# A change to a kernel

A Trainium2 kernel in raw Bass for eight cores. Each change is traced through the code before it is run; then its result is given, and at the end why.

## The inputs

The reference program's inputs, by name, type and shape, before any split over the cores:

~~~text
x: float32 [64, 256, 256]
ctx_1024: float32 [64, 120, 256]
mask_BxSxS2_bf1: bool [64, 256, 120]
g_xattn: float32 [1]
g_ffn: float32 [1]
L0_xattn_Wk: float32 [256, 256]
L0_xattn_bk: float32 [256]
L0_xattn_Wq: float32 [256, 256]
L0_xattn_bq: float32 [256]
L0_xattn_Wv: float32 [256, 256]
L0_xattn_bv: float32 [256]
L0_xattn_Wo: float32 [256, 256]
L0_xattn_bo: float32 [256]
L0_ffn_w_router: float32 [256, 16]
L0_ffn_w_fc: float32 [16, 256, 128]
L0_ffn_w_gate: float32 [16, 256, 128]
L0_ffn_w_proj: float32 [16, 128, 256]
~~~

## The kernel

This version passes the check below. Parts that the changes do not touch are left out, as marked.

~~~python
from contextlib import ExitStack
import numpy as np
import concourse.bass as bass
from concourse import mybir
F32 = mybir.dt.float32
F32R = mybir.dt.float32r
BF16 = mybir.dt.bfloat16
U8 = mybir.dt.uint8
U32 = mybir.dt.uint32
ACT = mybir.ActivationFunctionType
ALU = mybir.AluOpType
AX = mybir.AxisListType.X
CORES = 8
ROWS = 64
B, T, C, S2, H = ROWS // CORES, 256, 256, 120, 16
P = 128
HD = C // H
TT = T // P
CC = C // P
E, K, HE = 16, 2, 128
CAP = K * T // E
GB = 4
GROUPS = B // GB
QK = 4 * HD
HP = P // QK
NBLK = H // HP
SP2 = 128
MH = 8
BIG = float(2 ** 30)
EPS = 1e-5
SLOTS = E * CAP
QCH = SLOTS // P
EPC = P // CAP
LAST = B - 1
# ... lines 35 to 41 left out
        self.sem, self.names = sem, names
    def upto(self, name, n=0):
        return n * len(self.names) + self.names.index(name) + 1
def build(nc, x, ctx_in, mask, g_x, g_f, Wk, bk, Wq, bq, Wv, bv, Wo, bo, w_r, w_fc, w_gate, w_proj,
          c_ident, c_upper, c_causal, c_iota, c_first, c_shift, out):
    st = ExitStack()
    with st:
        def sb(name, shape, dt=F32):
            return st.enter_context(nc.sbuf_tensor(name, shape, dt))
        def sem(name):
            return st.enter_context(nc.semaphore(name))
        def steps(name, names):
            return Steps(sem(name), names.split())
        back_rows = sb("back_rows", [P, QCH * C])
        wo = back_rows[:, 0:CC * C].rearrange("p (c n) -> p c n", c=CC)
        wq, wkv = sb("wq", [P, 2, CC, C], F32R), sb("wkv", [P, 2, CC, 2 * C], F32R)
        wr = sb("wr", [P, CC, 2 * E])
        wg, wf = sb("wg", [P, E, CC, HE]), sb("wf", [P, E, CC, HE])
        wp = sb("wp", [P, E, C])
        biases = sb("biases", [P, QCH, C])
# ... lines 62 to 68 stand in the diff
        iota = sb("iota", [P, CAP])
        first = sb("first", [P, E])
        shift = sb("shift", [P, MH, S2], F32R)
        xin = sb("xin", [P, 2, TT, C])
        in_rows = sb("in_rows", [P, QCH * C])
        cin = in_rows[:, 0:2 * CC * S2].rearrange("p (n c k) -> p n c k", n=2, c=CC)
# ... lines 75 to 82 stand in the diff
        xnT = sb("xnT", [P, 2, CC, T], F32R)
        cT = sb("cT", [P, 2, CC, S2], F32R)
        yT = turn_rows[:, 1]
# ... lines 86 to 92 stand in the diff
        kf = in_rows[0:S2, 2 * CC * S2:2 * CC * S2 + C]
        kcat_all = sb("kcat", [P, H, 4, HD], F32R)
        kcat = kcat_all[0:S2]
        vext = sb("vext", [S2, 2, H, 2 * HD])
        rows_qy = sb("rows_qy", [P, 2, TT, C])
        qf, y = rows_qy[:, 0], rows_qy[:, 1]
        qcat = sb("qcat", [P, TT, H, 4, HD], F32R)
        qT = sb("qT", [P, NBLK, T], F32R)
        kbd = sb("kbd", [P, H, SP2], F32R)
# ... lines 102 to 105 left out
        x1 = sb("x1", [P, B, TT, C])
# ... lines 107 to 109 left out
        xn2 = sb("xn2", [P, GB, TT, C])
        small = lambda n: sb(n, [P, TT, GB, E])
        prob, eq, p2, ohs, posd = (small(n) for n in "prob eq p2 ohs posd".split())
# ... lines 113 to 126 stand in the diff
        flat_rows = lambda a, n: a[:, :, :].rearrange("p a b -> p (a b)") if n == 2 else a[:, :, :, :].rearrange("p a b c -> p (a b c)")
        chunks = lambda a: a.rearrange("p (q c) -> p q c", q=QCH)
# ... lines 129 to 146 left out
        ps = {f: [st.enter_context(nc.psum_tensor(f"ps_{f}{j}", [P, 512], F32)) for j in range(2)]
# ... lines 148 to 150 left out
        norm_bank = lambda b: ps["in"][0] if b < LAST else ps["out"][0]
# ... lines 152 to 154 left out
        ident_in, wk_in, wv_in, wq_in, bk_in, bq_in, bv_in = (sem(n) for n in "ident_in wk_in wv_in wq_in bk_in bq_in bv_in".split())
        causal_in, shift_in, gates_in, back_in, experts_in = (sem(n) for n in "causal_in shift_in gates_in back_in experts_in".split())
# ... lines 157 to 173 stand in the diff
        act_l = steps("act_l", "cT")
        act_a = steps("act_a", "xnT khi qhi0 kTa qT0a qT0b qT1a qT1b")
        pe_a = steps("pe_a", "xnT kv q kTa kTb qT0a qT0b qT1a qT1b")
        pe_b = steps("pe_b", " ".join(f"max{u}" for u in range(8)) + " shT0 shT1")
        dve_b = steps("dve_b", " ".join(f"max{u}" for u in range(8)))
# ... lines 179 to 209 left out
        staged_shift, staged_upper = work[:, 0:MH * S2], work[:, 1024:1024 + P]
# ... lines 211 to 216 left out
        CAUSAL = [(causal[:, :, :], c_causal)]
        SHIFT = [(staged_shift, c_shift)]
# ... lines 219 to 229 left out
        def _(sp):
# ... lines 231 to 240 left out
            sp.dma_start(xin[:, 0], x[0].rearrange("(t p) c -> p t c", p=P)).then_inc(x_in[0], 16)
# ... lines 242 to 245 left out
            sp.dma_start(msk[:, 0], mask[0].rearrange("(t p) k -> p t k", p=P)).then_inc(m_in[0], 16)
# ... lines 247 to 253 left out
            for m, entry in enumerate(EXPERTS):
                if m % 3 == 0:
                    sp.wait_ge(act_a.sem, act_a.upto("khi", m // 3 + 1))
# ... lines 257 to 266 left out
        def _(gp):
            def allowed(b):
                s = b % 2
# ... lines 270 to 276 stand in the diff
                nc.gpsimd.tensor_tensor(allow[:, :, :], allow[:, :, :], causal[:, :, :], ALU.mult).then_inc(gps_r.sem, 1)
            def mask_rows(b):
                s = b % 2
                gp.wait_ge(dve_r.sem, dve_r.upto("any", b))
# ... lines 281 to 295 stand in the diff
            def with_bias(b):
                s = b % 2
                gp.wait_ge(x_in[s], 16 * (b // 2 + 1))
                if b >= 2:
                    gp.wait_ge(dve_d.sem, dve_d.upto("x1", b - 2))
                nc.gpsimd.tensor_tensor(xb[:, s], xin[:, s], bob[:, :].unsqueeze(1).broadcast_to([P, TT, C]),
                                        ALU.add).then_inc(gps_x.sem, 1)
            def scale_out(b):
                gp.wait_ge(dve_d.sem, dve_d.upto("aggr", b))
                nc.gpsimd.tensor_tensor(veps2[:, :], mv2[:, :, 1], epst[:, :], ALU.add).then_inc(gps_d.sem, 1)
                gp.wait_ge(gps_d.sem, gps_d.upto("veps", b))
                nc.gpsimd.tensor_tensor(rstd2[:, :], veps2[:, :], power[:, :], ALU.pow).then_inc(gps_d.sem, 1)
            def low_half(b):
                gp.wait_ge(act_h.sem, act_h.upto("xh", b))
                nc.gpsimd.tensor_tensor(xl[:, b % GB], xn2[:, b % GB], xh[:, b % GB], ALU.subtract).then_inc(gps_h.sem, 1)
            def weigh(m):
                gp.wait_ge(dve_x.sem, dve_x.upto("take", m))
# ... lines 313 to 316 left out
            def gather(n):
                g, b, rows = n // GB, n % GB, gathered[n % ROWS_KEPT]
                gp.wait_ge(dve_t.sem, dve_t.upto("idx", g))
                gp.wait_ge(staged_out[n % STAGED], 16 * (n // STAGED + 1))
                if n >= ROWS_KEPT:
                    gp.wait_ge(dve_g.sem, dve_g.upto("fin", n - ROWS_KEPT))
                for t in range(TT):
                    for k in range(K):
                        nc.gpsimd.indirect_dma_start(rows[:, k, t, :], None, in_dram[n][:, :], bass.IndirectOffsetOnAxis(
                            ap=idx[:, g, t, k, b:b + 1], axis=0)).then_inc(rows_in[n % ROWS_KEPT], 16)
            def step(b):
# ... lines 328 to 333 stand in the diff
                    allowed(b + 2)
                if nxt:
                    with_bias(b + 1)
                if nxt2:
# ... lines 338 to 340 left out
                if nxt2:
                    mask_rows(b + 2)
# ... lines 343 to 358 stand in the diff
            nc.gpsimd.tensor_tensor(wq[:, 1], staged_q, wq[:, 0], ALU.subtract).then_inc(gps_c.sem, 1)
            mask_rows(0)
            allowed(1)
            scale_in(1)
            gp.wait_ge(act_c.sem, act_c.upto("v_hi"))
            nc.gpsimd.tensor_tensor(wkv[:, 1, :, C:2 * C], staged_v, wkv[:, 0, :, C:2 * C], ALU.subtract).then_inc(gps_c.sem, 1)
            low_context(1)
            mask_rows(1)
            gp.wait_ge(dve_c.sem, dve_c.upto("tbo"))
# ... lines 368 to 374 left out
            gp.wait_ge(pe_m.sem, pe_m.upto(f"ds{GB - 1}{CC - 1}", GROUPS - 1))
            gather(1)
            weigh(1)
            gp.wait_ge(pe_m.sem, pe_m.upto("gf3", GROUPS - 1))
            gather(2)
            weigh(2)
            gp.wait_ge(pe_m.sem, pe_m.upto("gf7", GROUPS - 1))
            gather(3)
            gp.wait_ge(pe_o.sem, pe_o.upto("pj1", GATHERED + 1))
            gather(GB)
        @block.scalar
        def _(act):
            def load(n):
                s, b = n % 2, n - 2
                act.wait_ge(gps_x.sem, gps_x.upto("xb", b))
                act.dma_start(xin[:, s], x[n].rearrange("(t p) c -> p t c", p=P)).then_inc(x_in[s], 16)
                act.wait_ge(gps_r.sem, gps_r.upto("cast", b))
                act.dma_start(msk[:, s], mask[n].rearrange("(t p) k -> p t k", p=P)).then_inc(m_in[s], 16)
# ... lines 393 to 401 left out
            def split_context(b):
                act.wait_ge(c_in[b % 2], 16 * (b // 2 + 1))
# ... lines 404 to 409 stand in the diff
                               ps["in"][0][:, :].rearrange("p (c t) -> p c t", c=CC)).then_inc(act_a.sem, 1)
            def split_k(b):
                act.wait_ge(dve_a.sem, dve_a.upto("kf", b))
                nc.scalar.copy(kcat[:, :, 0:2, :], kf[:, :].rearrange("p (h d) -> p h d", h=H).unsqueeze(2)
                               .broadcast_to([S2, H, 2, HD])).then_inc(act_a.sem, 1)
            def split_q(b):
                act.wait_ge(dve_a.sem, dve_a.upto("qf", b))
                if b == 0:
                    act.wait_ge(dve_r.sem, dve_r.upto("row", 0))
                nc.scalar.activation(qcat[:, 0, :, 0:4:2, :], qf[:, 0, :].rearrange("p (h d) -> p h d", h=H)
                                     .unsqueeze(2).broadcast_to([P, H, 2, HD]), ACT.Copy,
                                     scale=qscale[:, b % 2, 0:1]).then_inc(act_a.sem, 1)
            def shifts(b):
                for f in range(H // MH):
                    act.wait_ge(pe_b.sem, pe_b.upto(f"shT{f}", b))
                    nc.scalar.copy(shiftT[:, f, :], ps["max"][f][:, 0:T]).then_inc(act_b.sem, 1)
# ... lines 426 to 430 left out
            def turn_k(b):
                act.wait_ge(pe_a.sem, pe_a.upto("kTa", b))
                blk = ps["score"][0][:, 0:4 * S2].rearrange("p (g k) -> p g k", g=4)
                nc.scalar.copy(kbd[0:QK, 0:8:2, 0:S2], blk[0:QK])
                nc.scalar.copy(kbd[QK:P, 1:8:2, 0:S2], blk[QK:P]).then_inc(act_a.sem, 1)
            def turn_q(b, t):
                for f in range(2):
                    act.wait_ge(pe_a.sem, pe_a.upto(f"qT{t}{'ab'[f]}", b))
                    nc.scalar.copy(qT[:, 4 * f:4 * f + 4, t * P:(t + 1) * P],
                                   ps["in"][f][:, :].rearrange("p (g t) -> p g t", g=4)).then_inc(act_a.sem, 1)
# ... lines 441 to 466 left out
            def gates(g):
                for u in range(E // 2):
# ... lines 469 to 472 left out
                    nc.scalar.activation(th[:, u % 2], gate, ACT.Tanh, scale=0.5).then_inc(act_m.sem, 1)
# ... lines 474 to 488 left out
            def outputs(n):
# ... lines 490 to 492 left out
                for f in range(2):
                    act.wait_ge(pe_o.sem, pe_o.upto(f"pj{f}", n))
                    nc.scalar.copy(dst[:, 2 * f:2 * f + 2, :], ps["out"][f][:, :]
                                   .rearrange("p (q c) -> p q c", q=2)).then_inc(act_o.sem, 1)
            def step(b):
# ... lines 498 to 506 stand in the diff
                    high_half(b - 2)
                if nxt:
                    split_k(b + 1)
# ... lines 510 to 533 left out
                if nxt:
                    turn_q(b + 1, 0)
                if cur:
                    values(b, 1)
# ... lines 538 to 548 stand in the diff
            nc.scalar.copy(wkv[:, 0, :, 0:C], staged_k).then_inc(act_c.sem, 1)
            act.wait_ge(wq_in, 16)
            nc.scalar.copy(wq[:, 0], staged_q).then_inc(act_c.sem, 1)
            split_q(0)
            act.wait_ge(gps_c.sem, gps_c.upto("zeros"))
# ... lines 554 to 559 stand in the diff
            act.wait_ge(gates_in, 16 * len(GATES))
            nc.scalar.activation(tg_x[:, :], tg_x[:, :], ACT.Tanh)
            nc.scalar.activation(tg_f[:, :], tg_f[:, :], ACT.Tanh).then_inc(act_c.sem, 1)
            for b in range(B + 1):
                step(b)
            gates(0)
# ... lines 566 to 580 left out
        def _(dve):
            V = nc.vector
            heads = lambda a: a.rearrange("p (h d) -> p h d", h=H)
# ... lines 584 to 592 left out
            def normed(src, mv_, rs_, dst):
                for t in range(TT):
                    ins = V.tensor_scalar(dst[:, t, :], src[:, t, :], mv_[:, t, 0:1], rs_[:, t:t + 1],
                                          ALU.subtract, ALU.mult)
# ... lines 597 to 625 stand in the diff
                                ALU.subtract).then_inc(dve_a.sem, 1)
# ... lines 627 to 637 stand in the diff
                    dve.wait_ge(pe_first.sem, pe_first.upto("v"))
# ... lines 639 to 648 stand in the diff
                dve.wait_ge(pe_a.sem, pe_a.upto("q", b))
                V.tensor_tensor(qf[:, :, :], ps["in"][1][:, :].rearrange("p (t c) -> p t c", t=TT),
                                bqb[:, :].unsqueeze(1).broadcast_to([P, TT, C]), ALU.add).then_inc(dve_a.sem, 1)
            def split_q(b):
                dve.wait_ge(dve_r.sem, dve_r.upto("row", b))
                scale = qscale[:, b % 2, 1:2]
                dve.wait_ge(dve_a.sem, dve_a.upto("qf", b))
                V.tensor_scalar(qcat[:, 1, :, 0:4:2, :], heads(qf[:, 1, :]).unsqueeze(2).broadcast_to([P, H, 2, HD]),
                                scale, None, ALU.mult).then_inc(dve_a.sem, 1)
                for t in range(TT):
                    if t:
                        dve.wait_ge(dve_a.sem, dve_a.upto("qhi1", b))
                    else:
                        dve.wait_ge(act_a.sem, act_a.upto("qhi0", b))
# ... lines 663 to 665 left out
                    ins.then_inc(dve_a.sem, 1)
            def turn_k(b):
                dve.wait_ge(pe_a.sem, pe_a.upto("kTb", b))
                blk = ps["score"][1][:, 0:4 * S2].rearrange("p (g k) -> p g k", g=4)
                V.tensor_copy(kbd[0:QK, 8:16:2, 0:S2], blk[0:QK])
                V.tensor_copy(kbd[QK:P, 9:16:2, 0:S2], blk[QK:P]).then_inc(dve_k.sem, 1)
            def heads_normed(b):
                yh = [bank[:, :].rearrange("p (h d) -> p h d", h=H) for bank in ps["out"]]
                for t in range(TT):
                    dve.wait_ge(pe_d.sem, pe_d.upto(f"yn{t}", b))
                    V.reciprocal(rden[:, t, :], yh[t][:, :, HD]).then_inc(dve_d.sem, 1)
                for t in range(TT):
                    dve.wait_ge(dve_d.sem, dve_d.upto(f"rd{t}", b))
                    V.tensor_tensor(heads(y[:, t, :]), yh[t][:, :, 0:HD],
                                    rden[:, t, :].unsqueeze(2).broadcast_to([P, H, HD]), ALU.mult).then_inc(dve_d.sem, 1)
# ... lines 681 to 688 left out
                dve.wait_ge(dve_d.sem, dve_d.upto("aggr", b))
                dve.wait_ge(gps_d.sem, gps_d.upto("rstd", b))
                if b >= GB:
                    dve.wait_ge(gps_h.sem, gps_h.upto("xl", b - GB))
# ... lines 693 to 701 left out
            def choose_first(g):
                dve.wait_ge(dve_gl.sem, dve_gl.upto("glog", g))
                V.tensor_reduce(gm[:, :, :], glog[:, g], AX, ALU.max).then_inc(dve_t.sem, 1)
                dve.wait_ge(dve_t.sem, dve_t.upto("gm", g))
                V.tensor_tensor(glog[:, g], glog[:, g], per_e(gm), ALU.subtract).then_inc(dve_t.sem, 1)
                dve.wait_ge(dve_t.sem, dve_t.upto("sub", g))
                V.scalar_tensor_tensor(rows_of(eq[:, :, :, :]), rows_of(glog[:, g]), 0.0, early, ALU.is_equal,
                                       ALU.mult).then_inc(dve_t.sem, 1)
                dve.wait_ge(dve_t.sem, dve_t.upto("sc1", g))
                V.tensor_reduce(wm1[:, :, :], eq[:, :, :, :], AX, ALU.max).then_inc(dve_t.sem, 1)
                dve.wait_ge(dve_t.sem, dve_t.upto("wm1", g))
                V.tensor_tensor(oh[:, :, 0], eq[:, :, :, :], per_e(wm1), ALU.is_equal).then_inc(dve_t.sem, 1)
            def choose_second(g):
                dve.wait_ge(dve_t.sem, dve_t.upto("oh1", g))
                dve.wait_ge(act_t.sem, act_t.upto("gex", g))
                V.scalar_tensor_tensor(tiles_of(p2[:, :, :, :]), tiles_of(oh[:, :, 0]), -2.0, tiles_of(prob[:, :, :, :]),
                                       ALU.mult, ALU.add).then_inc(dve_t.sem, 1)
                dve.wait_ge(dve_t.sem, dve_t.upto("p2", g))
                V.tensor_reduce(m2[:, :, :], p2[:, :, :, :], AX, ALU.max).then_inc(dve_t.sem, 1)
# ... lines 721 to 723 left out
                V.tensor_tensor(rows_of(eq[:, :, :, :]), rows_of(eq[:, :, :, :]), early, ALU.mult).then_inc(dve_t.sem, 1)
                dve.wait_ge(dve_t.sem, dve_t.upto("sc2", g))
                V.tensor_reduce(wm2[:, :, :], eq[:, :, :, :], AX, ALU.max).then_inc(dve_t.sem, 1)
                dve.wait_ge(dve_t.sem, dve_t.upto("wm2", g))
                V.tensor_tensor(oh[:, :, 1], eq[:, :, :, :], per_e(wm2), ALU.is_equal).then_inc(dve_t.sem, 1)
# ... lines 729 to 734 stand in the diff
                dve.wait_ge(dve_t.sem, dve_t.upto("rk", g))
                V.tensor_tensor(posd[:, :, :, :], rk[:, :, 0], rk[:, :, 1], ALU.add).then_inc(dve_t.sem, 1)
# ... lines 737 to 741 left out
            def indices(g):
                rows = lambda a: a.rearrange("p t k b e -> p (t k b) e")
                V.tensor_tensor(rows(at[:, :, :, :, :]), rows(oh[:, :, :, :, :]),
                                base[:, :].unsqueeze(1).broadcast_to([P, TT * K * GB, E]), ALU.mult).then_inc(dve_t.sem, 1)
                flat = lambda a: a.rearrange("p t k b e -> p (t k b e)")
                dve.wait_ge(dve_t.sem, dve_t.upto("at", g))
                V.scalar_tensor_tensor(flat(at[:, :, :, :, :]), flat(rk[:, :, :, :, :]), float(CAP), flat(at[:, :, :, :, :]),
                                       ALU.min, ALU.add).then_inc(dve_t.sem, 1)
                dve.wait_ge(dve_t.sem, dve_t.upto("slot", g))
                V.tensor_reduce(isum[:, :, :, :].rearrange("p t k b -> p (t k b)"), rows(at[:, :, :, :, :]), AX,
                                ALU.add).then_inc(dve_t.sem, 1)
                dve.wait_ge(dve_t.sem, dve_t.upto("sum", g))
                V.tensor_copy(idx[:, g], isum[:, :, :, :]).then_inc(dve_t.sem, 1)
                V.tensor_scalar(wk[:, g, :, 0], gr[:, :, :], tg_f[:, 0:1], None, ALU.mult).then_inc(dve_t.sem, 1)
                V.scalar_tensor_tensor(wk[:, g, :, 1], gr[:, :, :], tg_f[:, 0:1], m2[:, :, :], ALU.mult,
                                       ALU.mult).then_inc(dve_t.sem, 1)
            def weights():
                g = GROUPS - 1
                V.tensor_tensor(ohs[:, :, :, :], oh[:, :, 0], oh[:, :, 1], ALU.add).then_inc(dve_w.sem, 1)
                V.tensor_tensor(prob[:, :, :, :], prob[:, :, :, :], per_e(gr), ALU.mult).then_inc(dve_w.sem, 1)
                dve.wait_ge(dve_w.sem, dve_w.upto("prob"))
                V.tensor_tensor(pk[:, :, :, :], prob[:, :, :, :], ohs[:, :, :, :], ALU.mult).then_inc(dve_w.sem, 1)
# ... lines 764 to 780 left out
                dve.wait_ge(gps_h.sem, gps_h.upto("xl", LAST))
# ... lines 782 to 798 left out
            def low_weights(m):
                for f in range(2):
                    dve.wait_ge(act_w.sem, act_w.upto(f"cT{f}", m))
                    hi, lo = (half[:, 2 * f:2 * f + 2, :] for half in combT[m])
                    V.tensor_tensor(lo, ps["max"][f][:, :].rearrange("p (q t) -> p q t", q=2), hi,
                                    ALU.subtract).then_inc(dve_l.sem, 1)
            def low_outputs(m):
                for f in range(2):
                    dve.wait_ge(act_o.sem, act_o.upto(f"oe{f}", GATHERED + m))
                    hi, lo = (half[:, 2 * f:2 * f + 2, :] for half in oe[m])
                    V.tensor_tensor(lo, ps["out"][f][:, :].rearrange("p (q c) -> p q c", q=2), hi,
                                    ALU.subtract).then_inc(dve_o.sem, 1)
            def add_rows(n):
                rows = gathered[n % ROWS_KEPT]
                dve.wait_ge(rows_in[n % ROWS_KEPT], 16 * TT * K * (n // ROWS_KEPT + 1))
# ... lines 814 to 820 left out
            def final(m):
                n = GATHERED + m
                dve.wait_ge(pe_c.sem, pe_c.upto("cl", m))
                V.scalar_tensor_tensor(x1[:, n], collect_banks[m][:, :].rearrange("p (t c) -> p t c", t=TT),
                                       tg_f[:, 0:1], x1[:, n], ALU.mult, ALU.add).then_inc(dve_f.sem, 1)
            def tables():
                dve.wait_ge(back_in, 16 * len(BACK))
                V.tensor_scalar(base[:, :], first[:, :], -float(CAP), float(E * CAP - 1), ALU.mult, ALU.add)
            def gated_bias():
                dve.wait_ge(gates_in, 16 * len(GATES))
# ... lines 831 to 836 stand in the diff
                    maxima(b, (0, 1))
                if nxt:
                    low_inputs(b + 1)
# ... lines 840 to 845 stand in the diff
                    heads_normed(b - 1)
                if nxt:
                    bias_k(b + 1)
                    bias_v(b + 1)
# ... lines 850 to 857 stand in the diff
                    bias_q(b + 1)
                if nxt2:
# ... lines 860 to 862 left out
                if nxt:
                    split_q(b + 1)
                if nxt2:
                    moments_in(b + 2)
                if b == LAST:
                    positions(0)
                    for e in range(2):
                        dispatch(0, e)
                if nxt:
# ... lines 872 to 879 stand in the diff
                    choose_first(0)
                if b == GB + 2:
# ... lines 882 to 900 stand in the diff
            step(B)
            dispatch(0, 2)
            dispatch(0, 3)
            slots_filled(0)
            residual(LAST)
            norm_again(LAST)
# ... lines 907 to 946 left out
        def _(pe):
            mm, tr = nc.tensor.matmul, nc.tensor.transpose
# ... lines 949 to 952 left out
            def turn_inputs(b):
                in0 = ps["in"][0]
                if b == 0:
                    pe.wait_ge(c_in[0], 16)
                    pe.wait_ge(wk_in, 16)
                    project_first(staged_k, 0).then_inc(pe_first.sem, 1)
# ... lines 959 to 965 stand in the diff
                ins.then_inc(pe_a.sem, 1)
            def keep_warm(n):
                for _ in range(n):
                    mm(ps["max"][0][:, :].rearrange("p (a b) -> p a b", b=P), ones[:, :],
                       ones[:, :].unsqueeze(1).broadcast_to([P, 4, P]), start=True, stop=True)
            THREE = ((0, 0), (1, 0), (0, 1))
            def project_kv(b):
                pe.wait_ge(gps_l.sem, gps_l.upto("cl", b - 1))
                pe.wait_ge(dve_a.sem, dve_a.upto("xl", b))
# ... lines 975 to 977 left out
                ins.then_inc(pe_a.sem, 1)
            def project_q(b, t):
                pe.wait_ge(dve_a.sem, dve_a.upto("xl", b))
                pairs = [(c, x, w) for x, w in THREE for c in range(CC)]
                for n, (c, x, w) in enumerate(pairs):
                    ins = mm(ps["in"][1][:, t * C:(t + 1) * C], xnT[:, x, c, t * P:(t + 1) * P], wq[:, w, c, :],
                             start=n == 0, stop=n == len(pairs) - 1)
                if t == TT - 1:
# ... lines 986 to 992 stand in the diff
                    for g in range(4):
                        ins = tr(ps["score"][f][:, g * S2:(g + 1) * S2].bitcast(F32R),
                                 flat(kcat[:, :, :, :])[:, (4 * f + g) * P:(4 * f + g + 1) * P], ident_r[0:S2, 0:S2])
                    ins.then_inc(pe_a.sem, 1)
            def turn_q(b, t):
                pe.wait_ge(dve_a.sem, dve_a.upto(f"qlo{t}", b))
                if b:
                    pe.wait_ge(dve_v.sem, dve_v.upto("v", b))
                for f in range(2):
                    if t:
                        pe.wait_ge(act_a.sem, act_a.upto(f"qT0{'ab'[f]}", b))
                    elif f == 0 and b >= 2:
                        pe.wait_ge(act_d.sem, act_d.upto("x2T", b - 2))
                    for g in range(4):
                        ins = tr(ps["in"][f][:, g * P:(g + 1) * P].bitcast(F32R),
                                 flat(qcat[:, t])[:, (4 * f + g) * P:(4 * f + g + 1) * P], ident_r[:, :])
# ... lines 1009 to 1015 stand in the diff
                    bank = ps["max"][u % 2]
                    if quad == 0:
                        pe.wait_ge(act_a.sem, act_a.upto(f"qT{t}b", b))
                    if u >= 2:
# ... lines 1020 to 1031 stand in the diff
                    pe.wait_ge(dve_b.sem, dve_b.upto("max7", b))
                    for t in range(TT):
                        ins = tr(ps["max"][f][:, t * P:(t + 1) * P].bitcast(F32R), shiftq[:, b % 2, t, f, :], ident_r[:, :])
                    ins.then_inc(pe_b.sem, 1)
            def scores(b, units):
                for u in units:
                    bank = score_banks[u % 4]
                    if u >= 4:
                        pe.wait_ge(act_s.sem, act_s.upto(f"e{u - 4}", b))
# ... lines 1041 to 1047 stand in the diff
                        mm(dst, kbd[:, h, 0:S2], qT[:, u, :], start=True, stop=False)
                        ins = mm(dst, shift[:, h % MH, :], shiftT[:, h // MH, :], start=False, stop=True)
                    ins.then_inc(pe_s.sem, 1)
            def values(b, f):
                for g in (2 * f, 2 * f + 1):
                    bank = ps["out"][f]
# ... lines 1054 to 1118 left out
                pe.wait_ge(gps_h.sem, gps_h.upto("xl", g * GB + b))
# ... lines 1120 to 1191 left out
            def step(b):
                prev, nxt = b >= 1, b + 1 < B
# ... lines 1194 to 1235 left out
            pe.wait_ge(act_a.sem, act_a.upto("xnT", 0))
# ... lines 1237 to 1289 left out
def _constants():
    n = np.arange(P)
    shift = np.zeros((P, MH, S2), np.float32)
# ... lines 1293 to 1322 left out
~~~

## The check

Each version is built for the chip and then run in the instruction-level simulator with its race detector on. The run must end, and the outputs must be finite and agree with the reference within bounds. A version can fail by a data race, a semaphore race, a deadlock, NaN or inf, wrong values, a read of memory that it has not written, or a refusal by the build. The simulator fills memory that was never written with NaN and refuses most reads of bytes that still belong to an earlier tile.

## Change 1, to the kernel above

~~~diff
--- before.py
+++ after.py
@@ -62,7 +62,6 @@
         bqb, bkb, bvb, bob = (biases[:, j] for j in range(QCH))
         tg_x, tg_f = sb("tg_x", [P, 1]), sb("tg_f", [P, 1])
         ident, ident_r = sb("ident", [P, P]), sb("ident_r", [P, P], F32R)
-        bigident = sb("bigident", [P, P], BF16)
         upper = sb("upper", [P, P], BF16)
         ones = sb("ones", [P, P], BF16)
         causal, allow = (back_rows[:, CC * C + j * TT * S2:CC * C + (j + 1) * TT * S2].rearrange("p (t k) -> p t k", t=TT) for j in range(2))
@@ -75,8 +74,8 @@
         msk = sb("msk", [P, 2, TT, S2], U8)
         stat = sb("stat", [P, TT, 6])
         mv = sb("mv", [P, TT, 2])
-        rstd = sb("rstd", [P, TT])
-        veps, veps2, power, epst = (sb(n, [P, TT]) for n in ("veps", "veps2", "power", "epst"))
+        rstd, less = sb("rstd", [P, TT]), sb("less", [P, TT])
+        veps, veps2, power, epst, minus = (sb(n, [P, TT]) for n in ("veps", "veps2", "power", "epst", "minus"))
         held, held_act, held_gp = sb("held", [P, 1]), sb("held_act", [P, 1]), sb("held_gp", [P, TT])
         turn_rows = sb("turn_rows", [P, K, TT, C])
         xn = turn_rows[:, 0]
@@ -86,7 +85,8 @@
         lgT = sb("lgT", [P, T])
         anyk = sb("anyk", [P, 2, TT])
         qscale = sb("qscale", [P, 2, TT])
-        maskneg = sb("maskneg", [P, 2, TT, SP2], BF16)
+        choice_rows = sb("choice_rows", [P, QCH * C])
+        masked = choice_rows[:, 0:2 * 4 * S2].rearrange("p (n h k) -> p n h k", n=2, h=4)
         shiftq = sb("shiftq", [P, 2, TT, H // MH, P], F32R)
         shiftT = sb("shiftT", [P, H // MH, T], F32R)
         xb = sb("xb", [P, 2, TT, C])
@@ -113,14 +113,14 @@
         glog = sb("glog", [P, GROUPS, TT, GB, E])
         pk, posc = small("pk"), small("posc")
         base = sb("base", [P, E])
-        at, isum = sb("at", [P, TT, K, GB, E]), sb("isum", [P, TT, K, GB])
+        isum = sb("isum", [P, TT, K, GB])
+        at, rk = (choice_rows[:, j * C:(j + 1) * C].rearrange("p (t k b e) -> p t k b e", t=TT, k=K, b=GB) for j in (2, 3))
         idx = sb("idx", [P, GROUPS, TT, K, GB], U32)
         wk = sb("wk", [P, GROUPS, TT, K, GB])
         gm, gs, gr, wm1, m2, wm2 = (sb(n, [P, TT, GB]) for n in "gm gs gr wm1 m2 wm2".split())
         oh = sb("oh", [P, TT, K, GB, E], BF16)
-        rk = sb("rk", [P, TT, K, GB, E])
         xh, xl = sb("xh", [P, GB, TT, C], F32R), sb("xl", [P, GB, TT, C], F32R)
-        th = sb("th", [P, 2, 2, P])
+        th = choice_rows[:, 0:2 * 2 * P].rearrange("p (n e q) -> p n e q", n=2, e=2)
         hid = sb("hid", [P, E, P])
         first_xnT = x1[:, LAST].rearrange("p t c -> p (t c)").rearrange("p (c t) -> p c t", c=CC)
         xe = work[:, :].rearrange("p (c e n) -> p c e n", c=CC, e=E)
@@ -157,17 +157,18 @@
         x_in, c_in, m_in = ([sem(f"{n}{j}") for j in range(2)] for n in ("x_in", "c_in", "m_in"))
         staged_out, rows_in = ([sem(f"{n}{j}") for j in range(m)] for n, m in (("staged_out", STAGED), ("rows_in", ROWS_KEPT)))
         out_done = sem("out_done")
-        dve_c = steps("dve_c", "idents tbo")
-        act_c = steps("act_c", "k_hi q_hi v_hi gates shift")
+        dve_c = steps("dve_c", "idents causal tbo shift")
+        act_c = steps("act_c", "k_hi q_hi v_hi gates")
         gps_c = steps("gps_c", "ones scales zeros k_lo q_lo v_lo")
         pe_first = steps("pe_first", "k v")
-        gps_r = steps("gps_r", "cast allow maskneg")
-        gps_a = steps("gps_a", "veps rstd")
+        gps_r = steps("gps_r", "cast allow mask")
+        gps_a = steps("gps_a", "veps rstd less")
         gps_x = steps("gps_x", "xb")
         gps_d = steps("gps_d", "veps rstd")
         dve_r = steps("dve_r", "any row")
         dve_n = steps("dve_n", "stats aggr")
-        dve_a = steps("dve_a", "xn xl kf klo qf qhi1 qlo0 qlo1")
+        dve_a = steps("dve_a", "xl kf qf qhi1 qlo0 qlo1")
+        gps_k, act_n = steps("gps_k", "klo"), steps("act_n", "xn")
         dve_k = steps("dve_k", "kTb")
         dve_v = steps("dve_v", "v")
         gps_l = steps("gps_l", "cl")
@@ -270,7 +271,7 @@
                 gp.wait_ge(m_in[s], 16 * (b // 2 + 1))
                 if b >= 1:
                     gp.wait_ge(dve_r.sem, dve_r.upto("any", b - 1))
-                    gp.wait_ge(gps_r.sem, gps_r.upto("maskneg", b - 1))
+                    gp.wait_ge(gps_r.sem, gps_r.upto("mask", b - 1))
                 nc.gpsimd.tensor_tensor(held_gp[:, :], epst[:, :], power[:, :], ALU.mult)
                 nc.gpsimd.tensor_copy(allow[:, :, :], msk[:, s]).then_inc(gps_r.sem, 1)
                 gp.wait_ge(gps_r.sem, gps_r.upto("cast", b))
@@ -281,15 +282,23 @@
                 if b >= 2:
                     gp.wait_ge(pe_b.sem, pe_b.upto("shT1", b - 2))
                 has = anyk[:, s].unsqueeze(2).broadcast_to([P, TT, S2])
-                nc.gpsimd.tensor_tensor(maskneg[:, s, :, 0:S2], allow[:, :, :], has, ALU.subtract)
                 for f in range(H // MH):
                     last = nc.gpsimd.tensor_tensor(shiftq[:, s, :, f, MH:P], allow[:, :, :], has, ALU.subtract)
                 last.then_inc(gps_r.sem, 1)
             def scale_in(b):
                 gp.wait_ge(dve_n.sem, dve_n.upto("aggr", b))
+                if b:
+                    gp.wait_ge(act_n.sem, act_n.upto("xn", b - 1))
+                nc.gpsimd.tensor_tensor(less[:, :], mv[:, :, 0], minus[:, :], ALU.mult)
                 nc.gpsimd.tensor_tensor(veps[:, :], mv[:, :, 1], epst[:, :], ALU.add).then_inc(gps_a.sem, 1)
                 gp.wait_ge(gps_a.sem, gps_a.upto("veps", b))
                 nc.gpsimd.tensor_tensor(rstd[:, :], veps[:, :], power[:, :], ALU.pow).then_inc(gps_a.sem, 1)
+                gp.wait_ge(gps_a.sem, gps_a.upto("rstd", b))
+                nc.gpsimd.tensor_tensor(less[:, :], less[:, :], rstd[:, :], ALU.mult).then_inc(gps_a.sem, 1)
+            def low_keys(b):
+                gp.wait_ge(act_a.sem, act_a.upto("khi", b))
+                nc.gpsimd.tensor_tensor(kcat[:, :, 2:4, :], kf[:, :].rearrange("p (h d) -> p h d", h=H).unsqueeze(2)
+                                        .broadcast_to([S2, H, 2, HD]), kcat[:, :, 0:2, :], ALU.subtract).then_inc(gps_k.sem, 1)
             def low_context(b):
                 gp.wait_ge(act_l.sem, act_l.upto("cT", b - 1))
                 nc.gpsimd.tensor_tensor(cT[:, 1], cin[:, b % 2], cT[:, 0], ALU.subtract).then_inc(gps_l.sem, 1)
@@ -328,6 +337,8 @@
                 prev, nxt, nxt2 = b >= 1, b + 1 < B, b + 2 < B
                 if nxt2 and b != 1:
                     allowed(b + 2)
+                if nxt:
+                    low_keys(b + 1)
                 if prev:
                     scale_out(b - 1)
                 if nxt2 and b == 1:
@@ -343,16 +354,17 @@
                     low_context(b + 2)
             nc.gpsimd.memset(ones[:, :], 1.0).then_inc(gps_c.sem, 1)
             nc.gpsimd.memset(power[:, :], -0.5)
+            nc.gpsimd.memset(minus[:, :], -1.0)
             nc.gpsimd.memset(epst[:, :], EPS).then_inc(gps_c.sem, 1)
             gp.wait_ge(gps_c.sem, gps_c.upto("scales"))
             nc.gpsimd.memset(vext[:, :, :, HD + 1:2 * HD], 0.0)
             nc.gpsimd.memset(vext[:, :, :, HD:HD + 1], 1.0)
             nc.gpsimd.memset(wr[:, :, E:2 * E], 0.0)
-            nc.gpsimd.memset(kbd[:, :, :].bitcast(F32), 0.0)
-            nc.gpsimd.memset(maskneg[:, :, :, S2:SP2], -1.0).then_inc(gps_c.sem, 1)
+            nc.gpsimd.memset(kbd[:, :, :].bitcast(F32), 0.0).then_inc(gps_c.sem, 1)
             scale_in(0)
-            gp.wait_ge(causal_in, 16 * len(CAUSAL))
+            gp.wait_ge(dve_c.sem, dve_c.upto("causal"))
             allowed(0)
+            low_keys(0)
             gp.wait_ge(act_c.sem, act_c.upto("k_hi"))
             nc.gpsimd.tensor_tensor(wkv[:, 1, :, 0:C], staged_k, wkv[:, 0, :, 0:C], ALU.subtract).then_inc(gps_c.sem, 1)
             gp.wait_ge(act_c.sem, act_c.upto("q_hi"))
@@ -404,6 +416,14 @@
                 if b >= 2:
                     act.wait_ge(pe_a.sem, pe_a.upto("kv", b - 1))
                 nc.scalar.copy(cT[:, 0], cin[:, b % 2]).then_inc(act_l.sem, 1)
+            def norm_in(b):
+                act.wait_ge(gps_a.sem, gps_a.upto("less", b))
+                if b:
+                    act.wait_ge(pe_a.sem, pe_a.upto("xnT", b - 1))
+                for t in range(TT):
+                    ins = nc.scalar.activation(xn[:, t, :], xin[:, b % 2, t, :], ACT.Identity, bias=less[:, t:t + 1],
+                                               scale=rstd[:, t:t + 1])
+                ins.then_inc(act_n.sem, 1)
             def inputs_turned(b):
                 act.wait_ge(pe_a.sem, pe_a.upto("xnT", b))
                 nc.scalar.copy(xnT[:, 0] if b else first_xnT,
@@ -498,9 +518,7 @@
                 prev, cur, nxt = b >= 1, b < B, b + 1 < B
                 if nxt:
                     inputs_turned(b + 1)
-                if b == 0:
-                    act.wait_ge(shift_in, 16 * len(SHIFT))
-                    nc.scalar.copy(shift[:, :, :], staged_shift.rearrange("p (j k) -> p j k", j=MH)).then_inc(act_c.sem, 1)
+                    act.wait_ge(act_n.sem, act_n.upto("xn", b))
                 if b + 2 < B:
                     load(b + 2)
                 if 2 <= b < GB + 2:
@@ -538,11 +556,13 @@
                 if nxt:
                     turn_q(b + 1, 1)
                 if b + 2 < B:
+                    norm_in(b + 2)
                     split_context(b + 2)
                 if b == GB + 1:
                     exponentials(0)
             act.wait_ge(gps_c.sem, gps_c.upto("scales"))
             nc.scalar.activation(held_act[:, :], power[:, 0:1], ACT.Copy)
+            norm_in(0)
             inputs_turned(0)
             split_k(0)
             act.wait_ge(wk_in, 16)
@@ -554,6 +574,7 @@
             turn_k(0)
             for t in range(TT):
                 turn_q(0, t)
+            norm_in(1)
             act.wait_ge(wv_in, 16)
             nc.scalar.copy(wkv[:, 0, :, C:2 * C], staged_v).then_inc(act_c.sem, 1)
             split_context(1)
@@ -597,29 +618,30 @@
                 return ins
             def moments_in(b):
                 dve.wait_ge(x_in[b % 2], 16 * (b // 2 + 1))
+                if b:
+                    dve.wait_ge(gps_a.sem, gps_a.upto("less", b - 1))
                 moments(b, xin[:, b % 2], stat, mv, dve_n)
-            def norm_in(b):
-                dve.wait_ge(dve_n.sem, dve_n.upto("aggr", b))
-                dve.wait_ge(gps_a.sem, gps_a.upto("rstd", b))
-                if b >= 1:
-                    dve.wait_ge(pe_a.sem, pe_a.upto("xnT", b - 1))
-                normed(xin[:, b % 2], mv, rstd, xn).then_inc(dve_a.sem, 1 if b else 2)
             def rows(b):
                 s = b % 2
                 dve.wait_ge(gps_r.sem, gps_r.upto("allow", b))
                 if b >= 2:
-                    dve.wait_ge(gps_r.sem, gps_r.upto("maskneg", b - 2))
+                    dve.wait_ge(gps_r.sem, gps_r.upto("mask", b - 2))
                 V.tensor_reduce(anyk[:, s], allow[:, :, :], AX, ALU.max).then_inc(dve_r.sem, 1)
                 dve.wait_ge(dve_r.sem, dve_r.upto("any", b))
-                V.tensor_scalar(qscale[:, s], anyk[:, s], HD ** -0.5, None, ALU.mult).then_inc(dve_r.sem, 1)
+                V.tensor_scalar(qscale[:, s], anyk[:, s], HD ** -0.5 / BIG, None, ALU.mult).then_inc(dve_r.sem, 1)
             def maxima(b, units):
                 s = b % 2
                 for u in units:
                     t, quad = divmod(u, 4)
                     dve.wait_ge(pe_b.sem, pe_b.upto(f"max{u}", b))
-                    V.tensor_reduce(shiftq[:, s, t, quad // 2, 4 * (quad % 2):4 * (quad % 2) + 4],
-                                    ps["max"][u % 2][:, :].rearrange("p (h k) -> p h k", h=4)[:, :, 0:S2],
-                                    AX, ALU.max).then_inc(dve_b.sem, 1)
+                    if u == 0:
+                        dve.wait_ge(gps_r.sem, gps_r.upto("mask", b))
+                    for j in range(4):
+                        h = 4 * (quad % 2) + j
+                        ins = V.tensor_tensor_reduce(masked[:, u % 2, j], ps["max"][u % 2][:, j * SP2:j * SP2 + S2],
+                                                     shiftq[:, s, t, quad // 2, MH:P].bitcast(F32), 1.0, -3.0e38, ALU.add, ALU.max,
+                                                     shiftq[:, s, t, quad // 2, h:h + 1])
+                    ins.then_inc(dve_b.sem, 1)
             def low_inputs(b):
                 dve.wait_ge(act_a.sem, act_a.upto("xnT", b))
                 V.tensor_tensor(xnT[:, 1], ps["in"][0][:, :].rearrange("p (c t) -> p c t", c=CC), xnT[:, 0],
@@ -627,11 +649,12 @@
             def bias_k(b):
                 if b:
                     dve.wait_ge(pe_a.sem, pe_a.upto("kv", b))
+                    dve.wait_ge(gps_k.sem, gps_k.upto("klo", b - 1))
                 else:
                     dve.wait_ge(bk_in, 16)
                     dve.wait_ge(pe_first.sem, pe_first.upto("k"))
                 bank = ps["in"][0] if b else ps["out"][0]
-                V.tensor_tensor(kf[:, :], bank[0:S2, 0:C], bkb[0:S2, :], ALU.add).then_inc(dve_a.sem, 1)
+                V.tensor_tensor(kf[:, :], bank[0:S2, 0:C], bkb[0:S2, :], ALU.add).then_inc(dve_a.sem, 1 if b else 2)
             def bias_v(b):
                 if b == 0:
                     dve.wait_ge(bv_in, 16)
@@ -639,10 +662,6 @@
                 bank = ps["in"][0] if b else ps["out"][1]
                 V.tensor_tensor(vext[:, b % 2, :, 0:HD], heads(bank[0:S2, C:2 * C]), heads(bvb[0:S2, :]),
                                 ALU.add).then_inc(dve_v.sem, 1)
-            def split_k(b):
-                dve.wait_ge(act_a.sem, act_a.upto("khi", b))
-                V.tensor_tensor(kcat[:, :, 2:4, :], heads(kf[:, :]).unsqueeze(2).broadcast_to([S2, H, 2, HD]),
-                                kcat[:, :, 0:2, :], ALU.subtract).then_inc(dve_a.sem, 1)
             def bias_q(b):
                 if b == 0:
                     dve.wait_ge(bq_in, 16)
@@ -729,6 +748,8 @@
                 V.tensor_reduce(gs[:, :, :], prob[:, :, :, :], AX, ALU.add).then_inc(dve_t.sem, 1)
             def positions(g):
                 dve.wait_ge(pe_t.sem, pe_t.upto("rk", g))
+                if g == 0:
+                    dve.wait_ge(dve_b.sem, dve_b.upto("max7", LAST))
                 flat = lambda a: a.rearrange("p t k b e -> p (t k b e)")
                 V.tensor_tensor(flat(rk[:, :, :, :, :]), flat(oh[:, :, :, :, :]), rank_bank[g][:, 0:TT * K * GB * E],
                                 ALU.mult).then_inc(dve_t.sem, 1)
@@ -831,6 +852,10 @@
                 V.tensor_copy(upper[:, :], staged_upper)
                 dve.wait_ge(act_c.sem, act_c.upto("gates"))
                 V.tensor_scalar(bob[:, :], bob[:, :], tg_x[:, 0:1], None, ALU.mult).then_inc(dve_c.sem, 1)
+            def steps_of_shift():
+                dve.wait_ge(shift_in, 16 * len(SHIFT))
+                V.tensor_scalar(shift[:, :, :], staged_shift.rearrange("p (j k) -> p j k", j=MH), 1.0, None,
+                                ALU.min).then_inc(dve_c.sem, 1)
             def step(b):
                 prev, cur, nxt, nxt2 = b >= 1, b < B, b + 1 < B, b + 2 < B
                 if cur:
@@ -840,6 +865,7 @@
                 if b == 0:
                     rows(1)
                     gated_bias()
+                    steps_of_shift()
                 if cur:
                     maxima(b, (2, 3))
                 if prev:
@@ -850,8 +876,6 @@
                 if cur:
                     maxima(b, (4, 5))
                     maxima(b, (6, 7))
-                if nxt:
-                    split_k(b + 1)
                 if prev and cur:
                     residual(b - 1)
                 if nxt:
@@ -872,8 +896,6 @@
                     turn_k(b + 1)
                 if b == GB:
                     logits(0)
-                if nxt2:
-                    norm_in(b + 2)
                 if b == 0:
                     tables()
                 if b == GB + 1:
@@ -882,19 +904,17 @@
                     choose_second(0)
             dve.wait_ge(gps_c.sem, gps_c.upto("scales"))
             moments_in(0)
-            norm_in(0)
             dve.wait_ge(ident_in, 16 * len(IDENT))
-            V.tensor_copy(ident_r[:, :], ident[:, :])
-            V.tensor_scalar(bigident[:, :], ident[:, :], BIG, None, ALU.mult).then_inc(dve_c.sem, 1)
+            V.tensor_copy(ident_r[:, :], ident[:, :]).then_inc(dve_c.sem, 1)
+            dve.wait_ge(causal_in, 16 * len(CAUSAL))
+            V.tensor_scalar(causal, causal, BIG, None, ALU.mult).then_inc(dve_c.sem, 1)
             bias_k(0)
-            split_k(0)
             bias_q(0)
             rows(0)
             split_q(0)
             dve.wait_ge(gps_c.sem, gps_c.upto("zeros"))
             turn_k(0)
             moments_in(1)
-            norm_in(1)
             bias_v(0)
             for b in range(B):
                 step(b)
@@ -959,7 +979,7 @@
                     pe.wait_ge(ident_in, 16 * len(IDENT))
                 else:
                     pe.wait_ge(act_a.sem, act_a.upto("qT1a", b - 1))
-                pe.wait_ge(dve_a.sem, dve_a.upto("xn", b))
+                pe.wait_ge(act_n.sem, act_n.upto("xn", b))
                 for c in range(CC):
                     for t in range(TT):
                         ins = tr(in0[:, c * T + t * P:c * T + (t + 1) * P], xn[:, t, c * P:(c + 1) * P], ident[:, :])
@@ -986,7 +1006,7 @@
                     ins.then_inc(pe_a.sem, 1)
             flat = lambda a: a.rearrange("p h r d -> p (h r d)")
             def turn_k(b):
-                pe.wait_ge(dve_a.sem, dve_a.upto("klo", b))
+                pe.wait_ge(gps_k.sem, gps_k.upto("klo", b))
                 for f in range(2):
                     if b >= 1:
                         pe.wait_ge(act_s.sem, act_s.upto(f"e{4 + f}", b - 1))
@@ -1009,7 +1029,6 @@
                     ins.then_inc(pe_a.sem, 1)
             def maxima(b, units):
                 s = b % 2
-                pe.wait_ge(gps_r.sem, gps_r.upto("maskneg", b))
                 pe.wait_ge(dve_k.sem, dve_k.upto("kTb", b))
                 for u in units:
                     t, quad = divmod(u, 4)
@@ -1020,12 +1039,10 @@
                         pe.wait_ge(dve_b.sem, dve_b.upto(f"max{u - 2}", b))
                     elif b >= 1:
                         pe.wait_ge(act_s.sem, act_s.upto(f"e{6 + u}", b - 1))
-                    mm(bank[:, :].rearrange("p (h k) -> p h k", h=4), bigident[:, :],
-                       maskneg[:, s, t, :].unsqueeze(1).broadcast_to([P, 4, SP2]), start=True, stop=False)
                     for p in range(2):
                         g = 2 * quad + p
                         ins = mm(bank[:, p * 2 * SP2:(p + 1) * 2 * SP2], qT[:, g, t * P:(t + 1) * P],
-                                 kbd[:, HP * g:HP * (g + 1), :].rearrange("p h k -> p (h k)"), start=False, stop=p == 1)
+                                 kbd[:, HP * g:HP * (g + 1), :].rearrange("p h k -> p (h k)"), start=True, stop=True)
                     ins.then_inc(pe_b.sem, 1)
             def shifts(b):
                 for f in range(H // MH):
@@ -1041,7 +1058,7 @@
                     if u == 0:
                         pe.wait_ge(act_b.sem, act_b.upto("shT1", b))
                     if b == 0 and u == 0:
-                        pe.wait_ge(act_c.sem, act_c.upto("shift"))
+                        pe.wait_ge(dve_c.sem, dve_c.upto("shift"))
                     for p in range(2):
                         h = 2 * u + p
                         dst = bank[0:S2, p * T:(p + 1) * T]
~~~

### Trace

1. The hunks, in order.
 - Tensors: `bigident`, `maskneg`, `at`, `rk` and `th` go as own tensors. `choice_rows` [P, 1024] comes in: `masked` in columns 0..959, `at` 512..767, `rk` 768..1023, `th` 0..511. `less` and `minus` are new.
 - Semaphores: `dve_c` "idents causal tbo shift"; `act_c` loses shift; `gps_r` mask; `gps_a` gains less; `dve_a` loses xn and klo; `gps_k` and `act_n` are new.
 - GpSimd: `mask_rows` without `maskneg`; `scale_in` makes `less`; `low_keys` is new; start-up memsets change.
 - ScalarE: `norm_in` is new; the shift copy goes; a wait stands before `load`.
 - VectorE: `norm_in` and `split_k` go; `maxima` uses `tensor_tensor_reduce`; `bias_k(0)` increments by 2; `causal` is scaled; `steps_of_shift` is new; `positions` gains a wait.
 - PE: waits are renamed; `maxima` drops the mask matmul and both matmuls start.

2. Mask values. `causal` becomes 0 or 2^30, so `allow` and `anyk` are 0 or 2^30. `shiftq[.., MH:P]` = allow - has is 0 or -2^30, and 0 throughout a row with nothing allowed. `qscale` is 2^30 * 0.25 / 2^30 = 0.25, or 0; all powers of two. Formerly the factor BIG sat in `bigident`, and its counterpart for the scores had to sit in `shift`; now `min(shift, 1.0)` takes any BIG down to 1 and leaves negative entries. The body of `_constants` is left out, so the entries themselves are not visible, but a large positive mask factor and a negative maximum factor both fit `min`. The values agree.

3. The new maxima. Input 0 is `ps["max"][u % 2][:, j*128 : j*128+120]`, the only PSUM input; input 1 is 120 columns of `shiftq` (8..127) in SBUF; the accumulator goes to column h in 0..7. The Trainium skill's PSUM page allows one PSUM tensor input to a VectorE instruction. Do the mask read and the accumulator write overlap? Columns 8..127 against 0..7: no. u=0 takes t=0, h=0..3; u=3 has quad 3, f=1, h=4..7; u=7 has t=1, f=1, h=4..7. All 32 columns are filled once. The initial -3e38 is below any -2^30 score.

4. Do the two `start=True` matmuls harm each other in one bank? The second clears bits over the whole bank, but the skill's PSUM page says bits and not data are cleared. Columns 0..255 and 256..511 are disjoint and nothing accumulates later. Both halves survive.

5. Who orders `shiftq` without PE's mask wait? VectorE waits `gps_r.upto("mask", b)` at u=0; `pe.wait_ge(dve_b.sem, dve_b.upto("max7", b))` precedes the transposes, so PE inherits it. Slot reuse at b=2: GpSimd waits `shT1` of batch 0, and VectorE writes columns 0..7 only after mask 2. The mask is 3 of 3 per batch in `gps_r`, as before. `kbd` zeros: VectorE `turn_k(0)` waits "zeros", and PE waits `kTb`.

6. `masked` reuse. u=2 rewrites the slot of u=0: VectorE waits `max2`, PE issued that after `dve_b max0`. Across batches, PE waits `act_s e6/e7` of b-1, which lies behind `shT` and so `max7`. Against `rk`: `positions(0)` runs in step 7 after maxima (6,7) and waits `max7` of LAST, count 64, which is reached. `at` follows in `indices`. `th` is written by ScalarE in `gates(0)`, after `shifts` of LAST waited for `shT`, which waited for `max7`. `th` ends at 512 where `at` begins. Shapes: 2*2*4*16 = 256 and 2*2*128 = 512. Closed.

7. `dve_a` counts: six per batch. `bias_k(0)` adds 2 (xl, kf), `bias_q(0)` makes 3, `split_q(0)` makes 6. `upto("kf", 0)` = 2 and `upto("qf", 0)` = 3. Does `bias_k(0)` block? `bias_k(0)` needs only `bk_in` and `pe_first` k, which PE issues at the head of `turn_inputs(0)`. For b=1: `low_inputs` 7, `bias_k` 8, `bias_q` 9, `split_q` 12. Right.

8. `less`. The first product has no increment; the next instruction increments veps. Is the last product's read of `less` ordered? GpSimd waits veps, then rstd. Each Q7 core takes the instructions in order on its own partitions, per the skill's GPSIMD page, and veps completes after all eight cores. The same partitions are used throughout, so the product is finished. `minus` is filled before `epst` increments "scales". `rstd` and `less` are rewritten after `act_n xn(b-1)`; `mv` is rewritten after `less(b-1)`.

9. `norm_in` on ScalarE gives rstd*x + (-mean*rstd), the right normalisation, with [P,1] pointers. `xn` is rewritten after `pe_a xnT(b-1)`. `xin` is refilled by `load(b+2)` after `act_n xn(b)` and `xb(b)`; the read by `moments_in` precedes `less`. The arrival of x reaches ScalarE through VectorE and GpSimd. `act_n` counts one per batch.

10. `low_keys`. It waits khi(b), behind kf(b). `bias_k(b+1)` waits klo(b) before rewriting `kf`. The write of the `kcat` low half needs PE's earlier transposes done: khi(b) follows kf(b), which follows `pe_a kv(b)`, issued after `turn_k(b-1)`, and PE matmuls end in order. All operands are SBUF and start at partition 0.

11. Deadlock at start-up. GpSimd: `scale_in(0)` needs aggr 0; `allowed(0)` needs causal; `low_keys(0)` needs khi(0), which needs kf(0). VectorE reaches kf after two DMAs. The q_lo product follows q_hi, which follows khi; VectorE takes qf(0), `rows(0)`, `split_q(0)` in that order. `allowed(0)` was already done. `turn_k(0)` needs klo and zeros, both past. `moments_in(1)` needs less 0; `scale_in(1)` needs xn 0 and aggr 1; ScalarE then runs `norm_in(1)` before v_hi, and GpSimd waits v_hi only after `scale_in(1)`. No cycle. The issue lines of the causal and shift DMAs are left out.

12. Deadlock in a middle step, b=3. GpSimd `low_keys(4)` waits khi(4), behind kf(4) after VectorE's `heads_normed(2)`, which uses earlier PE work. `scale_out(2)` needs VectorE's later `residual(2)`, which needs nothing from step 3 of GpSimd. ScalarE's `norm_in(5)` is near its step's end and needs aggr 5, made after `split_q(4)`; ScalarE has already done that share. `scale_in(5)` needs xn 4, from step 2. The exact place of `scale_in` is left out; the printed waits give no cycle.

13. Remaining places. `dve_c` increments in order 1 idents, 2 causal, 3 tbo, 4 shift; GpSimd's tbo wait is by name. PE waits `dve_c` shift before the first score, and VectorE issues it in step 0 before maxima (2,3), needing nothing of scores. Space shrinks: 5376 bytes per partition go, 4096 and two small tensors come.

14. Weighing. No fault was found. The riskiest new access is `masked`/`rk`/`th` sharing `choice_rows`, closed by `dve.wait_ge(dve_b.sem, dve_b.upto("max7", LAST))` and by ScalarE's `shT` wait. What remains open is the builder's view of an F32R accumulator output and the lines left out. The forecast is a pass.

Verdict before the run: it passes the check (chance of passing: 79 in 100).

### Result

The version passed the check. It also gave the right result on a Trainium2 chip.

## Why change 1 passed

A near version failed with a data race:

~~~text
RaceCondition: Single-core race (core 0)
WRITE(masked) without proper synchronization with prior op WRITE(masked) which is DVE instruction #25, but this WRITE is only synchronized with DVE instructions through #20.
Prior Instruction I-1143 : DVE TENSOR_TENSOR_REDUCE_ADD_MAX wait:S[gps_r]>=3 out=[dt.float32@masked_set:[[120, 128], [1, 120]], dt.float32r@shiftq_set:[[1024, 128], [1, 1]]] in=[dt.float32@ps_max0_set:[[512, 128], [1, 120]], dt.float32@shiftq_set+8:[[1024, 128], [1, 120]], -300000000000000000000000000000000000000, 1] isa_opcode=174 verify=True op_name=TENSOR_TENSOR_REDUCE_ADD_MAX rd1_en=True subdim=0 shape=CustomDveShape.TTSS imm2=0.0 row=1 perf_max=0 stateful=False 
[cut]
~~~

From that version to this one (the hunks that bear on the fault; 2 others are left out):

~~~diff
--- before.py
+++ after.py
@@ -86,5 +86,6 @@
         anyk = sb("anyk", [P, 2, TT])
         qscale = sb("qscale", [P, 2, TT])
-        masked = sb("masked", [P, S2])
+        choice_rows = sb("choice_rows", [P, QCH * C])
+        masked = choice_rows[:, 0:2 * 4 * S2].rearrange("p (n h k) -> p n h k", n=2, h=4)
         shiftq = sb("shiftq", [P, 2, TT, H // MH, P], F32R)
         shiftT = sb("shiftT", [P, H // MH, T], F32R)
@@ -638,5 +639,5 @@
                     for j in range(4):
                         h = 4 * (quad % 2) + j
-                        ins = V.tensor_tensor_reduce(masked[:, :], ps["max"][u % 2][:, j * SP2:j * SP2 + S2],
+                        ins = V.tensor_tensor_reduce(masked[:, u % 2, j], ps["max"][u % 2][:, j * SP2:j * SP2 + S2],
                                                      shiftq[:, s, t, quad // 2, MH:P].bitcast(F32), 1.0, -3.0e38, ALU.add, ALU.max,
                                                      shiftq[:, s, t, quad // 2, h:h + 1])
~~~

The easiest place to break is the scratch output of `tensor_tensor_reduce`. `maxima` issues four in a row on VectorE, and only the last increments `dve_b`; nothing waits between them. The rule comes from the message: two DVE writes of one place with no synchronization between them are reported as a race.

The line that keeps it right is `masked[:, u % 2, j]` over the 2 by 4 view of `choice_rows`: the four instructions write four separate runs of 120 columns. Within a batch a slot comes back only two units later, after VectorE has waited for `max{u}` of that unit from PE, which had itself waited for `dve_b` of `max{u - 2}`; between batches PE's wait for `act_s`, which lies behind `max7`, does this. The accumulators go to separate columns h.

The near version had `masked = sb("masked", [P, S2])` and `masked[:, :]`. Its message names I-1143, which reads `ps_max0_set` from its start and fills column 0 of `shiftq_set`, with `wait:S[gps_r]>=3`: u = 0, j = 0 of batch 0. The second write is cut off; likely it is j = 1.

Sharing `choice_rows` with `at`, `rk` and `th` is kept right by the `max7` wait in `positions` and by the `shT` wait of ScalarE's `shifts`. Removing either is not run.

The trace in hindsight. The forecast was right. Step 6 decided most of it: reuse after two units, and `rk` and `th` over `masked`. No step asks whether j = 0..3 of one unit may share a scratch run, the risk the near version met; step 3 separates only the accumulators. Step 14 therefore names a lesser risk.

Step 11 is false in "VectorE reaches kf after two DMAs": the printed waits are four, `x_in`, `ident_in`, `causal_in` and `bk_in`, besides those behind `pe_first`. Its conclusion stands.

Steps 2, 11 and 12 rest partly on left-out lines: `_constants`, the causal and shift DMA issue, the place of `scale_in`. The pass settles these, and step 14's doubt over the F32R accumulator output.

To carry over. When a VectorE reduction also writes an unread scratch output, check that consecutive instructions with no wait between them write separate runs, and that a wait orders each reuse of a run.
